# A change to a kernel

A Trainium2 kernel in raw Bass. Each change is traced through the code before it is run; then its result is given, and at the end why.

## The inputs

The reference program's inputs, by name, type and shape:

~~~text
x: float32 [12500, 256]
src: int32 [212500]
dst: int32 [212500]
edge_type_8: int32 [212500]
edge_weight: float32 [212500]
L0_gnn_weight: float32 [8, 8192]
L0_ffn_attention_mask: float32 [8, 1, 1, 512]
L0_ffn_wr: float32 [256, 1]
L0_ffn_br: float32 [1]
L0_ffn_w1: float32 [256, 1024]
L0_ffn_b1: float32 [1024]
L0_ffn_w2: float32 [1024, 256]
L0_ffn_b2: float32 [256]
L1_gnn_W: float32 [256, 256]
L1_gnn_att_src: float32 [4, 64]
L1_gnn_att_dst: float32 [4, 64]
L1_gnn_bias: float32 [256]
L1_ffn_Wg: float32 [256, 8]
L1_ffn_bg: float32 [8]
L1_ffn_W1: float32 [8, 256, 512]
L1_ffn_b1: float32 [8, 512]
L1_ffn_W2: float32 [8, 512, 256]
L1_ffn_b2: float32 [8, 256]
~~~

## The kernel

This version passes the check below. Parts that the changes do not touch are left out, as marked.

~~~python
from contextlib import ExitStack
import concourse.bass as bass
from concourse import mybir
F32 = mybir.dt.float32
I32 = mybir.dt.int32
ALU = mybir.AluOpType
ACT = mybir.ActivationFunctionType
AX = mybir.AxisListType
ds = bass.ds
P = 128
N = 12500
E = 212500
# ... lines 13 to 24 left out
ROW = -(-(-(-E // P)) // P) * P
CHUNKS = ROW
SPAN = 2
WIDE = SPAN * P
SPANS = CHUNKS // SPAN
KR = ROW // P
EPS = 1e-5
BIG = 1e30
U = 16
GRP = 4
ITER = CHUNKS // U
PICKS = 8
PARTS = 8
LOOK = 5
AHEAD = 8
SLOTS = 64
PAIRS = NT // 2
RING = 4
A_PAIRS = 15
GROUP_END = [A_PAIRS, PAIRS]
GROUP_CAP = [2 * P * (A_PAIRS + 1), 2 * P * (PAIRS - A_PAIRS + 1)]
GROUP_TILES = [4 * A_PAIRS + 2 * X - 2, 4 * (PAIRS - A_PAIRS) + 2 * X - 2]
TILES = sum(GROUP_TILES)
LATE = 4
SLOTS9 = PAIRS + LATE
OPEN = A_PAIRS + LATE + 1
SLOT_TILES = 2 * (SLOTS9 - OPEN)
ALONE = -(-GROUP_TILES[0] // RING) * RING
EXT = D + 2 * HEADS
MEAN, VAR, UNDER = D, D + 1, D + 2
# ... lines 55 to 62 stand in the diff
def by_tiles(eng, step, pairs=PAIRS, peel=1):
    for i in range(peel):
        step(2 * i, i, 0, 2)
        step(2 * i + 1, i, 1, 2)
    with eng.Fori(peel, pairs - 1) as i:
        step(2 * i, i, 0, 2)
        step(2 * i + 1, i, 1, 2)
    step(2 * pairs - 2, pairs - 1, 0, 1)
    step(2 * pairs - 1, pairs - 1, 1, 0)
def wait_past(eng, semaphore, n):
    if not isinstance(n, int) or n > 0:
        eng.wait_ge(semaphore, n)
def gnn_kernel(nc, a, out):
    ctx = ExitStack()
    def dram(name, shape, dt=F32):
        return nc.dram_tensor(name, shape, dt, kind="Internal").ap()
    rel_table = dram("rel_table", [R * NR, D])
    x2_rows = dram("x2_rows", [NR + P, D + 3])
    xp_table = dram("xp_table", [NR + P, EXT])
    exp_rows = [dram(f"exp_rows{g}", [X * GROUP_CAP[g] + X * P, EXT]) for g in range(2)]
    blank_rows = [dram(f"blank_rows{g}", [3 * P, EXT]) for g in range(2)]
    edge_rows = dram("edge_rows", [CHUNKS, 5, P])
    whole_rows = dram("whole_rows", [BATCHES, HEADS * BATCH])
    tail_rows = dram("tail_rows", [CHUNKS + 1, HEADS])
    with ctx:
        in_use = []
        def sem(name):
            in_use.append(nc.alloc_semaphore(name=name))
# ... lines 91 to 138 left out
        with ExitStack() as st:
# ... lines 140 to 159 left out
            product = [sem(f"s1_product{k}") for k in range(HALVES)]
# ... lines 161 to 164 left out
            with nc.Block() as block:
                @block.sync
                def _(sp):
# ... lines 168 to 179 left out
                    with sp.Fori(0, PAIRS - 1) as i:
# ... lines 181 to 201 left out
                def _(v):
                    def norm(t, i, b):
# ... lines 204 to 206 left out
                        v.sem_inc(stats_seen, 1)
# ... lines 208 to 211 left out
                    def evict(t, i, b):
                        v.wait_ge(product[0], t + 1)
# ... lines 214 to 245 left out
                def _(act):
# ... lines 247 to 249 left out
                    def step(t, i, b, left):
                        if left:
                            wait_past(act, product[1], t)
                            copy_hT(t + 1, 1 - b)
                        act.wait_ge(product[1], t + 1)
# ... lines 255 to 264 left out
                def _(pe):
# ... lines 266 to 270 left out
                    def step(t, i, b, left):
                        pe.wait_ge(hT_ready, t + 1)
                        for k in range(HALVES):
# ... lines 274 to 279 left out
                            mm.then_inc(product[k], 1)
# ... lines 281 to 284 left out
        with ExitStack() as st:
            rows = at(st, "s2_rows", [P, SLOTS, D])
            staged = at(st, "s2_staged", [P, 2, SLOTS // 2], I32)
            pick = at(st, "s2_pick", [P, PICKS, P])
            part = [bank(st, f"s2_part{k}", HALVES, P) for k in range(PARTS)]
            cleared = sem("s2_cleared")
            staged_go, staged_done, gather_go = sem("s2_staged_go"), sem("s2_staged_done"), sem("s2_gather_go")
            GROUPS = SLOTS // GRP
            gathered = [sem(f"s2_gathered{g}") for g in range(GROUPS)]
            picked, product, added = sem("s2_picked"), sem("s2_product"), sem("s2_added")
            ROUNDS2 = CHUNKS // SLOTS
            with nc.Block() as block:
                @block.scalar
                def _(act):
                    def stage(i, b):
                        act.sem_inc(staged_go, 1)
                        act.activation(staged[:, b, :], index[:, ds(i * SLOTS + b * (SLOTS // 2), SLOTS // 2)], ACT.Copy).then_inc(staged_done, 1)
                    stage(0, 0)
                    stage(0, 1)
                    with act.Fori(1, ROUNDS2) as i:
                        for b in range(2):
                            for g in range(b * GROUPS // 2, (b + 1) * GROUPS // 2):
                                act.wait_ge(gathered[g], 16 * GRP * i)
                            stage(i, b)
                @block.gpsimd
                def _(pool):
                    def gathers(i, g, first_pass):
                        if not first_pass:
# ... lines 313 to 318 stand in the diff
                            ).then_inc(gathered[g], 16)
                    for b in range(2):
# ... lines 321 to 345 stand in the diff
                        v.tensor_scalar(pick[:, s % PICKS, :], window[:, :], local[:, ds(c, 1)], weight[:, ds(c, 1)],
                                        ALU.is_equal, ALU.mult).then_inc(picked, 1)
                    def nodes(pair):
                        both = v.value_load(first[0:1, ds(pair, 1)], min_val=0, max_val=2 ** 31 - 1)
                        return [nc.s_assert_within(at_node, min_val=0, max_val=N,
                                                   skip_runtime_bounds_check_because="a destination, at most N")
                                for at_node in (both & 0xffff, both >> 16)]
                    def add(c, s, at_node):
                        v.wait_ge(product, c + 3)
                        v.wait_ge(added, c + PARTS)
                        v.tensor_tensor(sums[:, :, ds(at_node, P)], sums[:, :, ds(at_node, P)],
                                        part[s % PARTS][:, :, :], ALU.add).then_inc(added, 1)
                    v.memset(local[:, CHUNKS:CHUNKS + AHEAD], 0.0).then_inc(cleared, 1)
                    v.memset(weight[:, CHUNKS:CHUNKS + AHEAD], 0.0).then_inc(cleared, 1)
                    v.memset(first[:, 0:1], 0).then_inc(cleared, 1)
                    v.memset(sums[:, :, :], 0.0).then_inc(cleared, 1)
                    for k in range(PARTS - 2, PARTS):
                        v.memset(part[k][:, :, :], 0.0).then_inc(cleared, 1)
                    v.sem_inc(added, PARTS - 2)
                    v.wait_ge(cleared, 6)
                    for c in range(LOOK):
                        matrix(c, c)
                    with v.Fori(0, ITER) as i:
                        for s in range(U):
                            matrix(i * U + s + LOOK, s + LOOK)
                            if s % 2 == 0:
                                at_node = nodes(i * (U // 2) + s // 2)
                            add(i * U + s - 2, s - 2, at_node[s % 2])
# ... lines 374 to 378 left out
        with ExitStack() as st:
# ... lines 380 to 402 left out
            turned, hT_ready, product, xp_done = sem("s3_turned"), sem("s3_hT_ready"), sem("s3_product"), sem("s3_xp_done")
# ... lines 404 to 406 left out
            with nc.Block() as block:
# ... lines 408 to 456 left out
                def _(act):
# ... lines 458 to 462 left out
                    def copy_hT(q):
                        act.wait_ge(turned, q + 1)
                        if q > 1:
                            act.wait_ge(product, q - 1)
                        act.activation(hT[:, q % 2, :, :, :].rearrange("p j k c -> p (j k c)"), psH[q % 2].rearrange("p j d -> p (j d)"), ACT.Copy).then_inc(hT_ready, 1)
                    def keep_xp(q, j):
                        act.wait_ge(product, q + 1)
# ... lines 470 to 473 left out
                    def route(q):
                        act.wait_ge(product, q + 1)
# ... lines 476 to 496 left out
                def _(pe):
# ... lines 498 to 512 left out
                    def project(q):
# ... lines 514 to 520 left out
                        mm.then_inc(product, 1)
# ... lines 522 to 530 left out
                def _(v):
# ... lines 532 to 583 left out
                    for q in range(PAIRS):
                        more = q + 1 < PAIRS
                        if more:
# ... lines 587 to 590 left out
                        if more:
                            stats(q + 1, 0)
                        gained(q)
                        if more:
                            stats(q + 1, 1)
                        inverse(q)
                        if more:
                            moment(q + 1, 0)
                            moment(q + 1, 1)
                        if more:
# ... lines 601 to 612 left out
        with ExitStack() as st:
# ... lines 614 to 658 left out
            with nc.Block() as block:
# ... lines 660 to 701 left out
                def _(v):
# ... lines 703 to 759 left out
                    v.sem_inc(marked, 1)
# ... lines 761 to 779 left out
                    for g, tiles in enumerate(TRIPLES):
# ... lines 781 to 792 left out
                        v.sem_inc(listed, 1)
# ... lines 794 to 800 left out
        with ExitStack() as st:
# ... lines 802 to 827 left out
            normed, n2_turned, n2T_ready, product, xp_done = (sem(f"s5_{n}") for n in ("normed", "n2_turned", "n2T_ready", "product", "xp_done"))
# ... lines 829 to 832 left out
            def is_last(t, n=0):
                return isinstance(t, int) and t + n >= PARTED
            with nc.Block() as block:
# ... lines 836 to 875 left out
                def _(act):
# ... lines 877 to 882 left out
                    def keep_xp(t, i, b):
                        act.wait_ge(product, t + 1)
# ... lines 885 to 888 left out
                    def step(t, i, b):
                        if not isinstance(t, int) or t > 1:
# ... lines 891 to 899 left out
                        if not isinstance(t, int) or t > 0:
# ... lines 901 to 907 left out
                def _(pe):
# ... lines 909 to 919 left out
                    def project(t, b):
# ... lines 921 to 924 left out
                        mm.then_inc(product, 1)
                    def step(t, i, b):
                        later = not isinstance(t, int) or t > 0
# ... lines 928 to 952 left out
                def _(v):
# ... lines 954 to 965 left out
                    def result(t, i, b):
# ... lines 967 to 971 left out
                        v.sem_inc(x2_go, 1)
# ... lines 973 to 977 left out
                        v.sem_inc(stats_seen, 1)
# ... lines 979 to 1001 left out
        joins = at(edge_info, "s7_joins", [P, 3, BATCHES])
        apart_rows = at(edge_info, "s7_apart_rows", [BATCHES, BATCH])
# ... lines 1004 to 1007 left out
        with ExitStack() as st:
# ... lines 1009 to 1013 left out
            tails = at(st, "s8_tails", [BATCHES, 2, P])
            tails_by_head = at(st, "s8_tails_by_head", [BATCHES, 2, P])
            logits_now = at(st, "s8_logits_now", [P, 2, HEADS, BATCH])
            borders = at(st, "s8_borders", [P, BATCHES, 2])
            apart = at(st, "s8_apart", [P, 2 * GRP, P])
            pick = at(st, "s8_pick", [P, 2 * GRP, P])
# ... lines 1020 to 1045 left out
            psJ = part[3].rearrange("p a b -> p (a b)")[:, 0:3 * BATCHES].rearrange("p (j n) -> p j n", j=3)
# ... lines 1047 to 1050 left out
            gathered = [sem(f"s8_gathered{b}") for b in range(2)]
            cleared, front_in = sem("s8_cleared"), sem("s8_front_in")
            rows_scaled, apart_done, picked, product, added = (sem(f"s8_{n}") for n in ("rows_scaled", "apart_done", "picked", "product", "added"))
# ... lines 1054 to 1071 left out
            head_ends = at(st, "s7_head_ends", [BATCHES, BATCH], I32)
            tail_ends = at(st, "s7_tail_ends", [BATCHES, BATCH], I32)
            tail_before = at(st, "s7_tail_before", [BATCHES, BATCH], I32)
            joined = at(st, "s7_joined", [BATCHES, BATCH])
            spanned = at(st, "s7_spanned", [BATCHES, BATCH])
            by_head = scaled[0:BATCHES, 0:2, :].rearrange("p s (h c) -> p (s h c)", h=1).rearrange("p (j h s) -> p j h s", j=4, h=HEADS)
# ... lines 1078 to 1089 left out
            with nc.Block() as block:
                @block.sync
                def _(sp):
# ... lines 1093 to 1107 left out
                    def follow(i, b):
                        sp.wait_ge(gathered[b], LANDED * i + LANDED)
# ... lines 1110 to 1122 left out
                    sp.dma_start(tail_ends[:, :], ends_flat[last_at:last_at + CHUNKS].rearrange("(b s) -> b s", s=BATCH)).then_inc(chunks_in, 16)
                    sp.dma_start(tail_before[:, :], ends_flat[last_at - 1:last_at - 1 + CHUNKS].rearrange("(b s) -> b s", s=BATCH)).then_inc(chunks_in, 16)
                    sp.wait_ge(tail_in, 16 * KR)
                    sp.dma_start(tail_rows[1:CHUNKS + 1, :].rearrange("(q j) h -> q j h", q=P), rows[:, BATCH:BATCH + KR, D + HEADS:EXT]).then_inc(tails_out, 16)
                    sp.dma_start(tail_rows[0:1, :], rows[0:1, BATCH, D + HEADS:EXT]).then_inc(tails_out, 16)
                    sp.wait_ge(tails_out, 32)
                    sp.dma_start(tails[:, 1, :], tail_rows[1:CHUNKS + 1, :].rearrange("(b s) h -> b (s h)", s=BATCH)).then_inc(tails_in, 16)
                    sp.dma_start(tails[:, 0, :], tail_rows[0:CHUNKS, :].rearrange("(b s) h -> b (s h)", s=BATCH)).then_inc(tails_in, 16)
                    sp.wait_ge(edges_made, 1)
                    sp.dma_start(edge_rows.rearrange("(q k) c e -> q k c e", k=KR), edge_flags[:, :, :, :]).then_inc(edges_out, 16)
                    sp.wait_ge(joins_ready, 1)
                    sp.dma_start(whole_rows, by_head[:, 3, :, :].rearrange("b h s -> b (h s)")).then_inc(edges_out, 16)
                    sp.wait_ge(edges_out, 32)
                    load_edges(0, 0)
                    load_edges(1, 1)
                    with sp.Fori(0, BATCHES // 2 - 1) as i:
                        follow(i, 0)
                        follow(i, 1)
                    load_front()
                    sp.wait_ge(front_in, 16 * (HEADS * HALVES + 2))
                @block.gpsimd
                def _(pool):
                    def gather(s, b):
                        pool.indirect_dma_start(out=rows[:, b * BATCH + s, :], out_offset=None, in_=xp_table[0:NR, :],
                                                in_offset=bass.IndirectOffsetOnAxis(ap=index[:, b, s:s + 1], axis=0)).then_inc(gathered[b], 16)
                    def gathers(i, b):
                        pool.wait_ge(index_in[b], 16 * i + 16)
                        for g in range(BATCH // GRP):
# ... lines 1151 to 1157 stand in the diff
                    for j in range(KR):
                        pool.indirect_dma_start(out=rows[:, BATCH + j, :], out_offset=None, in_=xp_table[0:NR, :],
                                                in_offset=bass.IndirectOffsetOnAxis(ap=tail_index[:, j:j + 1], axis=0)).then_inc(tail_in, 16)
                    pool.wait_ge(index_in[0], 16)
                    for s in range(BATCH):
                        gather(s, 0)
                    pool.wait_ge(index_in[1], 16)
# ... lines 1165 to 1173 stand in the diff
                        if reused:
                            act.wait_ge(product, m * GRP - 2)
                        act.sem_inc(pick_go, 1)
                        for j in range(GRP):
                            act.activation(apart[:, half * GRP + j, :], window[:, :], ACT.Abs,
                                           bias=local[:, ds(m * GRP + j, 1)]).then_inc(apart_done, 1)
                        act.wait_ge(apart_done, m * GRP + GRP)
# ... lines 1181 to 1187 stand in the diff
                        act.wait_ge(below_top, 2 * n + 2)
                        act.sem_inc(exp_go, 1)
                        act.activation(weight[:, :], score[:, :], ACT.Exp).then_inc(exp_done, 1)
# ... lines 1191 to 1206 stand in the diff
                    matrices(1, 1, False)
                    take_logits(0, 0)
                    exponents(0)
                    keep_old_shares(0, 0)
# ... lines 1211 to 1217 stand in the diff
                    def turn_logits(n):
                        pe.wait_ge(logits_taken, n + 1)
                        for k in range(2):
                            mm = pe.transpose(psL[:, k, :], logits_now[:, k, :, :].rearrange("p h s -> p (h s)"), ident[:, :])
                        mm.then_inc(logits_turned, 1)
                    def turn_top(n):
                        pe.wait_ge(chunk_top, n + 1)
                        pe.transpose(psR[0:1, 0, :], top[:, P - 1:P], ident[:, :]).then_inc(top_turned, 1)
                    def return_top(n):
                        pe.wait_ge(top_row_done, n + 1)
                        pe.sem_inc(return_go, 1)
                        pe.transpose(psC[:, TOPS, 0:1], top_row[0:1, 0:P], ident[0:1, 0:1])
                        pe.transpose(psC[:, TOPS, 1:2], top_row[0:1, BATCH:BATCH + P], ident[0:1, 0:1]).then_inc(top_returned, 1)
                    def turn_sum(n):
                        pe.wait_ge(chunk_sum, n + 1)
                        pe.transpose(psR[0:1, 0, :], total[:, P - 1:P], ident[:, :])
                        pe.wait_ge(faded, 2 * n + 2)
                        pe.transpose(psR[0:1, 1, :], fades[:, 0:1], ident[:, :]).then_inc(sum_turned, 1)
                    def return_sum(n):
                        pe.wait_ge(sum_row_done, n + 1)
                        pe.sem_inc(return_go, 1)
                        pe.transpose(psC[:, SUMS, 0:1], sum_row[0:1, 0:P], ident[0:1, 0:1])
                        pe.transpose(psC[:, SUMS, 1:2], sum_row[0:1, BATCH:BATCH + P], ident[0:1, 0:1]).then_inc(sum_returned, 1)
                    def turn_shares(n, b):
                        pe.wait_ge(shared, n + 1)
                        pe.transpose(psW[b][:, 0:P], spare[:, :], ident[:, :])
                        pe.wait_ge(old_kept, n + 1)
                        pe.matmul(psW[b][:, P:P + BATCH], of_head[:, :], old_part[:, :], start=True, stop=True).then_inc(shares_turned, 1)
                    def combine(n, s):
                        c = n * BATCH + s
                        pe.wait_ge(rows_scaled, c + 1)
                        if s % GRP == 0:
                            pe.wait_ge(picked, n * (BATCH // GRP) + s // GRP + 1)
                        pe.wait_ge(added, c + 2)
                        for k in range(HALVES):
# ... lines 1253 to 1273 stand in the diff
                    pe.transpose(psB[1][0:1, :], whole[:, :], ident[:, :]).then_inc(border_turned, 1)
                    pe.wait_ge(carry_ready, 1)
                    pe.transpose(psS[:, 0:1], carry[0:1, 0:P], ident[0:1, 0:1]).then_inc(carry_turned, 1)
                    pe.wait_ge(joins_ready, 1)
                    for j in range(3):
                        mm = pe.transpose(psJ[:, j, :], by_head[:, j, :, :].rearrange("b h s -> b (h s)"), ident[0:BATCHES, 0:BATCHES])
                    mm.then_inc(joins_turned, 1)
                    pe.sem_inc(product, 2)
                    pe.wait_ge(tails_cut, 2)
                    for k in range(2):
                        mm = pe.transpose(psL[:, k, 0:BATCHES], tails_by_head[:, k, :], ident[0:BATCHES, 0:BATCHES])
                    mm.then_inc(tails_turned, 1)
                    pe.wait_ge(borders_made, 2)
                    turn_logits(0)
                    turn_top(0)
                    return_top(0)
                    turn_sum(0)
                    return_sum(0)
                    turn_shares(0, 0)
# ... lines 1293 to 1299 stand in the diff
                    def info(b, c):
                        return edges[:, b, c * P:(c + 1) * P]
                    def bring_top(n):
                        v.tensor_tensor(top_before[:, :], psC[:, TOPS, 1:2], joins[:, FIRST, ds(n, 1)], ALU.add).then_inc(top_before_done, 1)
                    def own_logits(i, b):
                        n = 2 * i + b
                        v.wait_ge(edges_in[b], 80 * i + 80)
                        v.wait_ge(logits_turned, n + 1)
                        v.tensor_tensor(to_node[:, :], psL[:, 1, :], info(b, NEW), ALU.add).then_inc(own_logit, 1)
                    def border_logits(n):
                        v.wait_ge(own_logit, n + 1)
                        v.tensor_tensor(to_node[:, 0:P:P - 1], to_node[:, 0:P:P - 1], borders[:, ds(n, 1), :].rearrange("p o k -> p (o k)"),
                                        ALU.max).then_inc(border_logit, 1)
                    def logits_ahead(n, b):
                        v.wait_ge(border_logit, n + 1)
                        v.tensor_tensor_scan(to_node[:, :], info(b, CUT), to_node[:, :], -BIG, ALU.add, ALU.max).then_inc(ahead_logit, 1)
                    def logits_back(n, b):
                        v.wait_ge(ahead_logit, n + 1)
                        v.tensor_tensor_scan(to_node[:, ::-1], info(b, BACK)[:, ::-1], to_node[:, ::-1], -BIG, ALU.add, ALU.max).then_inc(node_logit, 1)
                    def score_sums(n):
                        v.wait_ge(node_logit, n + 1)
                        v.tensor_tensor(score[:, 0:P], psL[:, 0, :], to_node[:, :], ALU.add).then_inc(score_sum, 1)
                    def scores(n):
                        v.wait_ge(score_sum, n + 1)
                        v.scalar_tensor_tensor(out=score[:, 0:P], in0=score[:, 0:P], scalar=0.2, in1=score[:, 0:P],
                                               op0=ALU.mult, op1=ALU.max).then_inc(score_done, 1)
                    def chunk_tops(n, b):
                        v.wait_ge(score_done, n + 1)
# ... lines 1328 to 1370 left out
                    def running_sums(n, b):
                        v.wait_ge(sum_carried_done, n + 1)
                        v.tensor_tensor_scan(total[:, :], info(b, GOES), weight[:, 0:P], sum_carried[:, 0:1], ALU.mult, ALU.add).then_inc(running_sum, 1)
                    def node_sums(n, b):
                        v.wait_ge(running_sum, n + 1)
                        v.tensor_tensor_scan(total[:, ::-1], info(b, BACK)[:, ::-1], total[:, ::-1], 0.0, ALU.add, ALU.max).then_inc(node_sum, 1)
                    def inverses(n):
                        v.wait_ge(node_sum, n + 1)
                        v.reciprocal(total[:, :], total[:, :]).then_inc(inverse, 1)
                    def shares(n):
                        v.wait_ge(inverse, n + 1)
                        v.tensor_tensor(spare[:, :], weight[:, 0:P], total[:, :], ALU.mult).then_inc(shared, 1)
                    def old_shares(n):
                        v.tensor_scalar(old_part[:, :], in_batch[:, :], sum_carried[:, 0:1], total[:, 0:1], ALU.mult, ALU.mult).then_inc(old_kept, 1)
                    def scale(n, b, s):
                        if s == 0:
                            v.wait_ge(old_ready, n + 1)
                        v.tensor_tensor(scaled[:, s % SCALED, :].rearrange("p (k h j) -> p k h j", k=HALVES, h=HEADS),
                                        rows[:, b * BATCH + s, 0:D].rearrange("p (k h j) -> p k h j", k=HALVES, h=HEADS),
                                        psW[b][:, s:P:BATCH].unsqueeze(1).unsqueeze(3).broadcast_to([P, HALVES, HEADS, CH // HALVES]),
                                        ALU.mult).then_inc(rows_scaled, 1)
                    def nodes(pair):
                        both = v.value_load(first[0:1, ds(pair, 1)], min_val=0, max_val=2 ** 31 - 1)
                        return [nc.s_assert_within(at_node, min_val=0, max_val=N,
                                                   skip_runtime_bounds_check_because="a destination, at most N")
                                for at_node in (both & 0xffff, both >> 16)]
                    def add(c, at_node, s, b):
                        v.wait_ge(product, c + 3)
# ... lines 1399 to 1459 stand in the diff
                        count[0] += 1
                        ins.then_inc(step_done, 1)
                        v.wait_ge(step_done, count[0])
                    def tiled(t):
                        return t[:, :].rearrange("p (k e) -> p k e", k=KR)
                    v.wait_ge(rows_in, 64)
                    then(v.tensor_tensor(goes_on[:, :], ends[:, :], before[:, :], ALU.is_equal))
                    then(v.tensor_tensor(loop[:, :], source[:, :], ends[:, :], ALU.is_equal))
                    v.tensor_reduce(whole[:, :], goes_on[:, :], AX.X, ALU.min).then_inc(border_ready, 1)
                    v.tensor_tensor_scan(loops[:, :], goes_on[:, :], loop[:, :], 0.0, ALU.mult, ALU.add).then_inc(border_ready, 1)
                    then(v.tensor_scalar(edge_flags[:, :, NEW, :], tiled(loop), 1.0, BIG, ALU.subtract, ALU.mult))
                    then(v.tensor_copy(edge_flags[:, :, GOES, :], tiled(goes_on)))
                    then(v.memset(edge_flags[:, :, GOES, 0:1], 1.0))
                    then(v.tensor_scalar(edge_flags[:, :, CUT, :], edge_flags[:, :, GOES, :], 1.0, BIG, ALU.subtract, ALU.mult))
                    v.wait_ge(border_turned, 1)
                    then(v.tensor_copy(kept_row[:, :], psB[1][0:1, :]))
                    then(v.memset(carry[:, 0:1], 0.0))
                    v.tensor_tensor_scan(carry[:, 1:P + 1], kept_row[:, :], psB[0][0:1, :], 0.0, ALU.mult, ALU.add).then_inc(carry_ready, 1)
                    then(v.tensor_tensor(edge_flags[:, :, BACK, :], tiled(ends), tiled(after), ALU.is_equal))
                    then(v.tensor_scalar(edge_flags[:, :, BACK, :], edge_flags[:, :, BACK, :], 1.0, BIG, ALU.subtract, ALU.mult))
                    v.wait_ge(carry_turned, 1)
                    then(v.tensor_copy(start[:, :], psS[:, 0:1]))
                    then(v.tensor_tensor_scan(loops[:, :], goes_on[:, :], loop[:, :], start[:, 0:1], ALU.mult, ALU.add))
                    then(v.scalar_tensor_tensor(out=loops[:, :], in0=loops[:, :], scalar=1.0, in1=loop[:, :],
                                                op0=ALU.is_equal, op1=ALU.mult))
                    v.tensor_scalar(edge_flags[:, :, TIMES, :], tiled(loops), 1.0, None, ALU.add).then_inc(edges_made, 1)
                    v.wait_ge(chunks_in, 80)
                    v.tensor_tensor(local[:, :], chunk_first[:, :], chunk_ends[:, :], ALU.subtract)
# ... lines 1488 to 1506 left out
                    def each_head(t):
                        return t[:, :].unsqueeze(1).broadcast_to([BATCHES, HEADS, BATCH])
# ... lines 1509 to 1511 left out
                    then(v.tensor_copy(by_head[:, FIRST, :, 0:1], apart_rows[:, 0:1].unsqueeze(1).broadcast_to([BATCHES, HEADS, 1])))
# ... lines 1513 to 1516 left out
                    v.sem_inc(info_made, 1)
# ... lines 1518 to 1525 left out
                    v.sem_inc(added, 3)
                    v.wait_ge(tails_in, 32)
                    v.tensor_tensor(tails_by_head[:, 0, :].rearrange("b (h s) -> b h s", h=HEADS), tails[:, 0, :].rearrange("b (s h) -> b h s", h=HEADS),
                                    apart_rows[:, :].unsqueeze(1).broadcast_to([BATCHES, HEADS, BATCH]), ALU.add).then_inc(tails_cut, 1)
# ... lines 1530 to 1532 left out
                    for k in range(2):
                        v.tensor_copy(borders[:, :, k], psL[:, k, 0:BATCHES]).then_inc(borders_made, 1)
                    v.wait_ge(borders_made, 2)
                    v.wait_ge(edges_out, 32)
                    v.sem_inc(begun, 1)
                    v.memset(sums[:, 0, :], 0.0).then_inc(cleared, 1)
                    v.wait_ge(cleared, 9)
                    bring_top(0)
                    own_logits(0, 0)
                    border_logits(0)
                    logits_ahead(0, 0)
                    logits_back(0, 0)
                    score_sums(0)
                    scores(0)
                    chunk_tops(0, 0)
                    tops_across(0, 0)
                    carry_top(0)
                    running_tops(0, 0)
                    node_tops(0, 0)
                    below_tops(0)
                    weights(0, 0)
                    bring_sum(0)
                    chunk_sums(0, 0)
                    fade(0)
                    keep_fades(0)
                    sums_across(0)
                    carry_sum(0)
                    running_sums(0, 0)
                    node_sums(0, 0)
                    inverses(0)
                    shares(0)
                    old_shares(0)
# ... lines 1565 to 1571 stand in the diff
                        add(CHUNKS - 2 + s, at_node[s], BATCH - 2 + s, 1)
        edge_info.close()
        end_stage()
        w1_b1 = at(ctx, "exp_w1_b1", [P, X, HALVES * H1 + H1 // P])
        w2 = at(ctx, "exp_w2", [P, X, H1 // P * D])
        b2 = at(ctx, "exp_b2", [P, X, D])
        tile_row = at(ctx, "tile_row", [1, TILES], I32)
        tile_exp = at(ctx, "tile_exp", [1, TILES], I32)
        exp_in = sem("exp_in")
        with ExitStack() as st:
            x2 = at(st, "s9_x2", [P, 2, 2, D])
            below = at(st, "s9_below", [P, 2, 2, D])
            x3 = at(st, "s9_x3", [P, 3, 2, D])
            stat = at(st, "s9_stat", [P, 2, 2, 6])
            mv = at(st, "s9_mv", [P, 2, 2, 2])
            ve = at(st, "s9_ve", [P, 2, 2])
            rstd = at(st, "s9_rstd", [P, 2, 2])
            hT = at(st, "s9_hT", [P, 2, HALVES, P])
            lower = at(st, "s9_lower", [P, X, X])
            upto = at(st, "s9_upto", [P, P])
            base_i = at(st, "s9_base_i", [P, 2, X], I32)
            base = at(st, "s9_base", [P, 2, X])
            limit_i = at(st, "s9_limit_i", [P, X], I32)
            limit = at(st, "s9_limit", [P, X])
            gate = at(st, "s9_gate", [P, 2, 2, X])
            least_of = at(st, "s9_least_of", [P, 2, X, X])
            order = at(st, "s9_order", [P, 2, X, X])
            rank = at(st, "s9_rank", [P, 2, 2, X])
# ... lines 1600 to 1658 left out
            def rest_of_tiles(eng, step):
                for t in range(SLOT_TILES, ALONE):
                    step(t, t // 2, t % 2, 2, t % RING, t // RING)
                with eng.Fori(ALONE // RING, TILES // RING - 1) as i:
# ... lines 1663 to 1666 left out
            with nc.Block() as block:
                @block.sync
                def _(sp):
# ... lines 1670 to 1691 left out
                    def load_tile(t, g, s):
                        if not isinstance(t, int) or t >= RING:
# ... lines 1694 to 1729 left out
                    with sp.Fori(ALONE // RING, TILES // RING) as i:
# ... lines 1731 to 1733 left out
                def _(pool):
# ... lines 1735 to 1753 left out
                    def add_to_out(t, i, b, left, s, r):
                        pool.wait_ge(ids_kept, t + 1)
                        wait_past(pool, y_out[b], 16 * i)
                        pool.sem_inc(out_go, 1)
# ... lines 1758 to 1851 left out
                def _(pe):
# ... lines 1853 to 1904 left out
                    def down(t, b, k):
                        e = expert(pe, t)
                        pe.wait_ge(active, t + 1)
                        if isinstance(t, int) and t <= SLOT_TILES:
# ... lines 1909 to 1911 left out
                        pe.sem_inc(down_go, 1)
# ... lines 1913 to 1948 left out
                def _(v):
# ... lines 1950 to 2064 left out
                    def first_weights(t, b):
# ... lines 2066 to 2068 left out
                        v.sem_inc(w1_go, 1)
                        v.tensor_copy(w1_now[:, b, :], w1_b1[:, ds(e, 1), :].rearrange("p o n -> p (o n)")).then_inc(w1_ready, 1)
                    def result(t, i, b, s, k):
# ... lines 2072 to 2074 left out
                        v.sem_inc(y_go, 1)
# ... lines 2076 to 2094 left out
                    for q in range(SLOTS9):
                        t = tile_of(q)
                        more, one, three = q + 1 < PAIRS, 0 <= q - 1 < PAIRS, 0 <= q - 3 < PAIRS
# ... lines 2098 to 2101 left out
                        if more:
# ... lines 2103 to 2119 left out
                        if more:
# ... lines 2121 to 2123 left out
                        if more:
# ... lines 2125 to 2127 left out
                        if more:
# ... lines 2129 to 2133 left out
                        if more:
# ... lines 2135 to 2138 left out
                        if more:
# ... lines 2140 to 2160 left out
def lay_out(x, src, dst, edge_type_8, edge_weight, L0_gnn_weight, L0_ffn_wr, L0_ffn_br, L0_ffn_w1, L0_ffn_b1,
# ... lines 2162 to 2164 left out
    def padded(v, value):
        return np.concatenate([v, np.full(P * ROW - E, value, v.dtype)])
# ... lines 2167 to 2217 left out
~~~

## The check

Each version is built for the chip and then run in the instruction-level simulator with its race detector on. The run must end, and the outputs must be finite and agree with the reference within bounds. A version can fail by a data race, a semaphore race, a deadlock, NaN or inf, wrong values, a read of memory that it has not written, or a refusal by the build. The simulator fills memory that was never written with NaN and refuses most reads of bytes that still belong to an earlier tile.

## Change 1, to the kernel above

~~~diff
--- before.py
+++ after.py
@@ -55,8 +55,10 @@
 KEPT = 4
 BATCH = 32
 BATCHES = CHUNKS // BATCH
+FILLED = -(-E // P)
 LANDED = 16 * BATCH
 SCALED = 4
+LATE_AT = {9: 18, 12: 20, 13: 21, 14: 22, 15: 23, 17: 24, 19: 25, 20: 26, 22: 27, 24: 28, 26: 29, 27: 30, 28: 31}
 MOVED = 6
 DIGITS = 7
 CUT, GOES, BACK, NEW, TIMES = range(5)
@@ -313,6 +315,8 @@
                             pool.wait_ge(product, SLOTS * i - SLOTS + (g + 1) * GRP + 2)
                         pool.sem_inc(gather_go, 1)
                         for s in range(g * GRP, (g + 1) * GRP):
+                            if isinstance(i, int) and i * SLOTS + s >= FILLED:
+                                continue
                             pool.indirect_dma_start(
                                 out=rows[:, s, :], out_offset=None, in_=rel_table[:, :],
                                 in_offset=bass.IndirectOffsetOnAxis(ap=staged[:, 2 * s // SLOTS, s % (SLOTS // 2):s % (SLOTS // 2) + 1], axis=0),
@@ -321,25 +325,32 @@
                         pool.wait_ge(staged_done, b + 1)
                         for g in range(b * GROUPS // 2, (b + 1) * GROUPS // 2):
                             gathers(0, g, True)
-                    with pool.Fori(1, ROUNDS2) as i:
+                    def later_round(i):
                         for b in range(2):
                             pool.wait_ge(staged_done, 2 * i + b + 1)
                             for g in range(b * GROUPS // 2, (b + 1) * GROUPS // 2):
                                 gathers(i, g, False)
+                    with pool.Fori(1, ROUNDS2 - 1) as i:
+                        later_round(i)
+                    later_round(ROUNDS2 - 1)
                 @block.tensor
                 def _(pe):
-                    pe.sem_inc(product, 2)
-                    with pe.Fori(0, ROUNDS2) as i:
+                    def combine_round(i):
                         for s in range(SLOTS):
                             c = i * SLOTS + s
                             if s % GRP == 0:
-                                pe.wait_ge(gathered[s // GRP], 16 * GRP * i + 16 * GRP)
+                                pad = max(0, c + GRP - FILLED) if isinstance(i, int) else 0
+                                pe.wait_ge(gathered[s // GRP], 16 * GRP * i + 16 * (GRP - pad))
                             pe.wait_ge(picked, c + 1)
                             pe.wait_ge(added, c + 1)
                             for k in range(HALVES):
                                 mm = pe.matmul(part[s % PARTS][:, k, :], rows[:, s, k * P:(k + 1) * P], pick[:, s % PICKS, :],
                                                start=True, stop=True)
                             mm.then_inc(product, 1)
+                    pe.sem_inc(product, 2)
+                    with pe.Fori(0, ROUNDS2 - 1) as i:
+                        combine_round(i)
+                    combine_round(ROUNDS2 - 1)
                 @block.vector
                 def _(v):
                     def matrix(c, s):
@@ -1151,7 +1162,8 @@
                             pool.wait_ge(rows_scaled, (2 * i + b - 2) * BATCH + (g + 1) * GRP)
                             pool.sem_inc(gather_go, 1)
                             for s in range(g * GRP, (g + 1) * GRP):
-                                gather(s, b)
+                                if not isinstance(i, int) or (2 * i + b) * BATCH + s < FILLED:
+                                    gather(s, b)
                     pool.iota(line_i[:, :], pattern=[[0, 1]], base=0, channel_multiplier=1).then_inc(made7, 1)
                     pool.iota(col_i[:, :], pattern=[[1, P]], base=0, channel_multiplier=0).then_inc(made7, 1)
                     pool.wait_ge(tail_index_in, 16)
@@ -1165,9 +1177,11 @@
                     pool.wait_ge(tails_out, 32)
                     for s in range(BATCH):
                         gather(s, 1)
-                    with pool.Fori(1, BATCHES // 2) as i:
+                    with pool.Fori(1, BATCHES // 2 - 1) as i:
                         gathers(i, 0)
                         gathers(i, 1)
+                    gathers(BATCHES // 2 - 1, 0)
+                    gathers(BATCHES // 2 - 1, 1)
                 @block.scalar
                 def _(act):
                     def matrices(m, half, reused=True):
@@ -1181,7 +1195,8 @@
                         act.activation(pick[:, half * GRP:(half + 1) * GRP, :], apart[:, half * GRP:(half + 1) * GRP, :],
                                        ACT.Relu, bias=ones[:, 0:1], scale=-1.0).then_inc(picked, 1)
                     def take_logits(i, b):
-                        act.wait_ge(gathered[b], LANDED * i + LANDED)
+                        pad = max(0, (2 * i + b + 1) * BATCH - FILLED) if isinstance(i, int) else 0
+                        act.wait_ge(gathered[b], LANDED * i + LANDED - 16 * pad)
                         act.activation(logits_now[:, :, :, :], rows[:, b * BATCH:(b + 1) * BATCH, D:EXT].rearrange("p s (k h) -> p k h s", k=2),
                                        ACT.Copy).then_inc(logits_taken, 1)
                     def exponents(n):
@@ -1191,16 +1206,16 @@
                     def keep_old_shares(n, b):
                         act.wait_ge(shares_turned, n + 1)
                         act.activation(old_share[:, b, :], psW[b][:, P:P + BATCH], ACT.Copy).then_inc(old_ready, 1)
-                    def body(i, b, more=True, most=True):
+                    def body(i, b, more=True, most=True, late=False):
                         n = 2 * i + b
                         for g in range(BATCH // GRP):
                             if most or g < BATCH // GRP - 2:
                                 matrices(n * (BATCH // GRP) + g + 2, g % 2)
-                            if more and g == 1:
+                            if more and g == (4 if late else 1):
                                 take_logits(i + b, 1 - b)
-                            if more and g == 4:
+                            if more and g == (6 if late else 4):
                                 exponents(n + 1)
-                            if more and g == 6:
+                            if more and g == (7 if late else 6):
                                 keep_old_shares(n + 1, 1 - b)
                     act.wait_ge(info_made, 1)
                     matrices(0, 0, False)
@@ -1211,7 +1226,7 @@
                     with act.Fori(0, BATCHES // 2 - 1) as i:
                         body(i, 0)
                         body(i, 1)
-                    body(BATCHES // 2 - 1, 0)
+                    body(BATCHES // 2 - 1, 0, late=True)
                     body(BATCHES // 2 - 1, 1, more=False, most=False)
                 @block.tensor
                 def _(pe):
@@ -1253,21 +1268,21 @@
                             mm = pe.matmul(part[s % 4][:, k, :], scaled[:, s % SCALED, k * P:(k + 1) * P], pick[:, s % (2 * GRP), :],
                                            start=True, stop=True)
                         mm.then_inc(product, 1)
-                    def body(i, b, more=True):
+                    def body(i, b, more=True, late=False):
                         n = 2 * i + b
                         for s in range(BATCH):
                             combine(n, s)
-                            if more and s == 9:
+                            if more and s == (LATE_AT[9] if late else 9):
                                 turn_logits(n + 1)
-                            if more and s == 15:
+                            if more and s == (LATE_AT[15] if late else 15):
                                 turn_top(n + 1)
-                            if more and s == 17:
+                            if more and s == (LATE_AT[17] if late else 17):
                                 return_top(n + 1)
-                            if more and s == 22:
+                            if more and s == (LATE_AT[22] if late else 22):
                                 turn_sum(n + 1)
-                            if more and s == 24:
+                            if more and s == (LATE_AT[24] if late else 24):
                                 return_sum(n + 1)
-                            if more and s == 28:
+                            if more and s == (LATE_AT[28] if late else 28):
                                 turn_shares(n + 1, 1 - b)
                     pe.wait_ge(border_ready, 2)
                     pe.transpose(psB[0][0:1, :], loops[:, ROW - 1:ROW], ident[:, :])
@@ -1293,7 +1308,7 @@
                     with pe.Fori(0, BATCHES // 2 - 1) as i:
                         body(i, 0)
                         body(i, 1)
-                    body(BATCHES // 2 - 1, 0)
+                    body(BATCHES // 2 - 1, 0, late=True)
                     body(BATCHES // 2 - 1, 1, more=False)
                 @block.vector
                 def _(v):
@@ -1399,61 +1414,61 @@
                         v.wait_ge(added, c + 5)
                         v.scalar_tensor_tensor(out=sums[:, :, ds(at_node, P)], in0=sums[:, :, ds(at_node, P)], scalar=old_share[:, b, s:s + 1],
                                                in1=part[s % 4], op0=ALU.mult, op1=ALU.add).then_inc(added, 1)
-                    def body(i, b, more=True):
+                    def body(i, b, more=True, late=False):
                         n = 2 * i + b
                         for s in range(BATCH):
                             scale(n, b, s)
                             if more:
-                                if s == 12:
+                                if s == (LATE_AT[12] if late else 12):
                                     bring_top(n + 1)
-                                if s == 13:
+                                if s == (LATE_AT[13] if late else 13):
                                     border_logits(n + 1)
-                                if s == 14:
+                                if s == (LATE_AT[14] if late else 14):
                                     logits_back(n + 1, 1 - b)
-                                if s == 15:
+                                if s == (LATE_AT[15] if late else 15):
                                     scores(n + 1)
-                                if s == 17:
+                                if s == (LATE_AT[17] if late else 17):
                                     tops_across(n + 1, 1 - b)
-                                if s == 19:
+                                if s == (LATE_AT[19] if late else 19):
                                     carry_top(n + 1)
-                                if s == 20:
+                                if s == (LATE_AT[20] if late else 20):
                                     node_tops(n + 1, 1 - b)
-                                if s == 22:
+                                if s == (LATE_AT[22] if late else 22):
                                     weights(n + 1, 1 - b)
                                     bring_sum(n + 1)
-                                if s == 24:
+                                if s == (LATE_AT[24] if late else 24):
                                     keep_fades(n + 1)
-                                if s == 26:
+                                if s == (LATE_AT[26] if late else 26):
                                     carry_sum(n + 1)
-                                if s == 27:
+                                if s == (LATE_AT[27] if late else 27):
                                     node_sums(n + 1, 1 - b)
-                                if s == 28:
+                                if s == (LATE_AT[28] if late else 28):
                                     shares(n + 1)
                                     old_shares(n + 1)
                             if s % 2 == 0:
                                 at_node = nodes(n * (BATCH // 2) + s // 2)
                             add(n * BATCH + s - 2, at_node[s % 2], (s - 2) % BATCH, b if s >= 2 else 1 - b)
                             if more:
-                                if s == 12:
+                                if s == (LATE_AT[12] if late else 12):
                                     own_logits(i + b, 1 - b)
-                                if s == 13:
+                                if s == (LATE_AT[13] if late else 13):
                                     logits_ahead(n + 1, 1 - b)
-                                if s == 14:
+                                if s == (LATE_AT[14] if late else 14):
                                     score_sums(n + 1)
-                                if s == 15:
+                                if s == (LATE_AT[15] if late else 15):
                                     chunk_tops(n + 1, 1 - b)
-                                if s == 19:
+                                if s == (LATE_AT[19] if late else 19):
                                     running_tops(n + 1, 1 - b)
-                                if s == 20:
+                                if s == (LATE_AT[20] if late else 20):
                                     below_tops(n + 1)
-                                if s == 22:
+                                if s == (LATE_AT[22] if late else 22):
                                     chunk_sums(n + 1, 1 - b)
                                     fade(n + 1)
-                                if s == 24:
+                                if s == (LATE_AT[24] if late else 24):
                                     sums_across(n + 1)
-                                if s == 26:
+                                if s == (LATE_AT[26] if late else 26):
                                     running_sums(n + 1, 1 - b)
-                                if s == 27:
+                                if s == (LATE_AT[27] if late else 27):
                                     inverses(n + 1)
                     count = [0]
                     def then(ins):
@@ -1565,7 +1580,7 @@
                     with v.Fori(0, BATCHES // 2 - 1) as i:
                         body(i, 0)
                         body(i, 1)
-                    body(BATCHES // 2 - 1, 0)
+                    body(BATCHES // 2 - 1, 0, late=True)
                     body(BATCHES // 2 - 1, 1, more=False)
                     at_node = nodes(CHUNKS // 2)
                     for s in range(2):
~~~

### Trace

1. Hunks in order.
- Constants: new `FILLED` and `LATE_AT`.
- Stage 2 pool `gathers`: skips chunks at or past `FILLED`; touches `rows`, `gathered[g]`.
- Stage 2 pool loop: last round peeled.
- Stage 2 PE: `combine_round`, last round peeled, a smaller `gathered` wait.
- Stage 8 pool: skips gathers of chunks at or past `FILLED`; last pair of batches peeled.
- Stage 8 scalar: `take_logits` wait lowered by `16 * pad`; `body(..., late=True)` moves `take_logits`, `exponents`, `keep_old_shares` to g = 4, 6, 7.
- Stage 8 PE: turns moved by `LATE_AT` in the late body.
- Stage 8 vector: the logit chain moved by `LATE_AT`; `late=True` on the body of batch `BATCHES - 2`.

2. Constants. E / P = 212500 / 128 = 1660.16, so `FILLED` = 1661. `ROW` = 13 * 128 = 1664 = `CHUNKS`. `BATCHES` = 52, `ROUNDS2` = 26. Chunks 1661, 1662 and 1663 hold padding only.

3. Stage 2 counts. Do the skipped increments starve a wait? In round 25, chunks 1600 to 1663, slots 61 to 63 are skipped. Group 15 therefore gets one increment of 16, for 25 * 64 + 16 = 1616. PE waits with c = 1660 and pad = max(0, 1664 - 1661) = 3: `16 * GRP * i + 16 * (GRP - pad)` = 1600 + 16 = 1616. The other groups have pad 0. Round 0 is an int, but its chunks are below 64, so nothing is skipped. `stage(i, b)` waits for at most 16 * 4 * 25 = 1600, which round 24 completes. The counts meet.

4. Does PE read unwritten rows at slots 61 to 63? Round 24 gathered into them, and PE waited for that at group 15 with 1600. The data is old but written. Its product is scaled by `weight[:, ds(c, 1)]`, whose padding value is set in lines left out. Nothing printed makes the result non-finite.

5. Stage 8 gathers. For batch 51, `gathers(25, 1)` skips s = 29, 30, 31, so `gathered[1]` ends at 512 * 25 + 512 - 48 = 13264. `take_logits(25, 1)` has pad = 52 * 32 - 1661 = 3 and waits for 13264. The calls from the Fori loop reach `take_logits(25, 0)` and `take_logits(24, 1)` at most, both full batches. `follow` runs to i = 24 and waits for 12800, which is met. Slots 61 to 63 hold batch 49 rows, finite and already waited for by `take_logits(24, 1)`. They belong to padding edges, whose destination is at most N by the assertion text; how node N is dropped is in lines left out. No hazard follows from the printed lines.

6. The late body on the scalar engine. It runs with i = 25, b = 0, n = 50 and `most=True`, so each g first calls `matrices(n * 8 + g + 2, g % 2)`, with `reused` at its default True. Its first line is `act.wait_ge(product, m * GRP - 2)`. How far must PE be? The seed is `pe.sem_inc(product, 2)`, and each `combine` adds one, so after chunk c the count is c + 3. This agrees with `add`, which waits for `product` at c + 3. The wait for m therefore needs chunk 4m - 5. With m = 402 + g, that is chunk 1603 + 4g, which is s = 4g + 3 of batch 50.
- g = 1: product 1610, s = 7.
- g = 4: m = 406, product 1622, s = 19.
- g = 6: s = 27.
- g = 7: s = 31.

7. Where does PE first depend on the moved scalar work? In PE's late body, after `combine(n, s)`, `s == LATE_AT[9]` gives s = 18 and calls `turn_logits(51)`. Its first line is `pe.wait_ge(logits_taken, n + 1)` with n = 51, so it needs 52. `logits_taken` rises by one per `take_logits`: batch 0 in the prologue, and batches 1 to 50 from the 25 loop trips. That makes 51, and the 52nd comes from `take_logits(25, 1)` in the late body.

8. Can that call be reached? In the scalar's late body it stands under `if more and g == (4 if late else 1)`, after the `matrices(406, 0)` call of the same g. That call opens with a wait for product 1622, which needs `combine` of chunk 1619 (s = 19). PE has completed chunk 1618 (s = 18), so product stands at 1621, and it waits in `turn_logits` ahead of s = 19 in its stream. Each engine runs its own instruction stream and the two meet only through semaphores, as the Trainium skill's architecture overview states; the wait on one side stands before the increment on the other.

9. Could something else supply the missing count? `product` gets its 2 from the sem_inc and one from each `combine` on PE; no other printed line in stage 8 raises it. `logits_taken` is raised only by `take_logits`. Could PE's wait let later matmuls pass? The skill's TensorE page allows only LDWEIGHTS to be pulled ahead, with MATMULs in program order, so s = 19 cannot complete first. The unchanged schedule is the comparison: g = 1 needs s = 7 and `turn_logits` comes after s = 9, so two combines were to spare. Here the need is s = 19 and the position is 18, one short.

10. The other moved positions. `exponents` after g = 6 needs s = 27, and `turn_sum` comes after `combine` 27, so it is level. `keep_old_shares` after g = 7 needs s = 31, and `turn_shares` comes after `combine` 31. Those two do not form the same cycle. VectorE's `bring_top` and later steps lie at s = 20 onward, and its `own_logits` waits for `logits_turned`, which never arrives, so VectorE stops as well and cannot free the pair.

11. Weighing. The shortened gathers balance their counts and reread written rows. The cycle of steps 6 to 9 does not depend on timing: in batch 50 ScalarE waits for product 1622 before taking the logits, while PE at product 1621 waits for those logits before combining chunk 1619. Stage 2 and the loop batches run before it without a printed fault. The forecast is a deadlock in stage 8, in the first late body.

Verdict before the run: it deadlocks (chance of passing: 3 in 100).

### Result

The version deadlocked.

~~~text
DeadlockException: Deadlock detected!
simulate(): machine quiescent with 12 timeline(s) still parked — deadlock:
  Core 0: ACT waits for PE, PE waits for ACT.
  The program has branches, so an instruction said to be still to come may never run.
  Core 0: ACT is stuck at I-13895 (EventSemaphore, just before kernel.py:1192): s8_product (Sem118) is 1621 and must be >= 1622. PE I-14614 (Matmult, kernel.py:1268) would add 1, but comes 4 instructions after I-14609, where PE is stuck; 44 more instructions would add to it.
  Core 0: PE is stuck at I-14609 (Matmult, kernel.py:1236): s8_logits_taken (Sem120) is 51 and must be >= 52. ACT I-13903 (Activation, kernel.py:1200) would add 1, but comes 6 instructions after I-13895, where ACT is stuck.
  Core 0: PL is stuck at I-17445 (EventSemaphore, just before kernel.py:95): barrier_Pool_Activation_PE_DVE_SP_gather (Sem96) is 1 and must be >= 4. ACT I-17436 (Drain, just after kernel.py:1195) would add 1, but comes 
~~~

## Trying a fix

Steps 6 to 9 found this fault: ACT's `s8_product` is 1621 against 1622, and PE's `s8_logits_taken` is 51 against 52. The repair must put `turn_logits` after `combine` 19. Moving only `LATE_AT[9]` does so and keeps the late gather wait.

~~~diff
--- before.py
+++ after.py
@@ -59,5 +59,5 @@
 LANDED = 16 * BATCH
 SCALED = 4
-LATE_AT = {9: 18, 12: 20, 13: 21, 14: 22, 15: 23, 17: 24, 19: 25, 20: 26, 22: 27, 24: 28, 26: 29, 27: 30, 28: 31}
+LATE_AT = {9: 19, 12: 20, 13: 21, 14: 22, 15: 23, 17: 24, 19: 25, 20: 26, 22: 27, 24: 28, 26: 29, 27: 30, 28: 31}
 MOVED = 6
 DIGITS = 7
~~~

`combine` 19 raises `product` to 1622, so ACT passes `matrices(406, 0)` and takes the logits. VectorE has scaled row 20 before `own_logits` waits, so PE can reach 19. The later pairs, `exponents` with 27 and `keep_old_shares` with 31, are level and do not cross. The risk is a wait or buffer reuse in left-out helpers, or a fault in batch 51 that the deadlock hid; both look small. Chance of passing: 87 in 100.

The patched version passed the check.

The run confirms that the cycle is gone and that the level positions of `exponents` and `keep_old_shares` hold in the simulator; the patched version was not run on a chip. The patch cures the fault, keeps the change whole, and gives up one combine between the turn and `own_logits`. "The repair must put" is too strong: `g == (4 if late else 1)` with 3 for 4 needs only s = 15.

## Why change 1 failed

The rule comes from the code: across two in-order streams, no wait may stand ahead of an increment that the partner needs before it can reach the increment waited for. Before the change, `take_logits` at g = 1 asked for s = 7 and the turn came after s = 9, and that distance protected these lines.

A chip would likely hang as well (not run): the Trainium skill's hang page names unsatisfiable semaphore waits as a cause.

The trace in hindsight. Steps 6 to 8 decided it and hold. The message's one pending PE increment plus "44 more" equals the 45 combines left, 13 in batch 50 and 32 in batch 51.

Steps 4 and 5 leaned on left-out lines for the padding weights and the dropping of node N. The patched version keeps the skipped gathers and lowered waits, so the check accepts them. Step 10 saw no cycle at `exponents` or `keep_old_shares`; the patched version leaves them at g = 6 and g = 7 and passes, which bears that out.

To carry over. When work is moved later in one body on several engines, recompute for each moved call the count its engine has waited for by then, and compare it with the position where the partner engine stops for that call's result.
